# Reassigning PSUM banks for the expert units and the state-space section, with the matching waits on the PE, ACT and DVE queues

A Trainium2 kernel in raw Bass, reviewed for correctness before it was run.

## The reference

~~~python
import numpy as np
import jax
import jax.numpy as jnp
def _softmax(x, axis=-1):
    return jax.nn.softmax(x, axis=axis)
def _gelu(x):
    return jax.nn.gelu(x, approximate=True)
def _silu(x):
    return jax.nn.silu(x)
def _sigmoid(x):
    return jax.nn.sigmoid(x)
def _layernorm(x, axis=-1, eps=1e-05):
    m = jnp.mean(x, axis=axis, keepdims=True)
    v = jnp.var(x, axis=axis, keepdims=True)
    return (x - m) / jnp.sqrt(v + eps)
def _scatter_add(tgt, idx, src, axis=0):
    return tgt.at[idx].add(src)
def _segment_sum(src, seg, n):
    return jax.ops.segment_sum(src, seg, n)
kernel_name = 'mk_macaron_d1_jaxref_r8_510dfc'
def setup_inputs(seed: int=0):
    np.random.seed(seed)
    _w = jnp.asarray
    def _L0_attn_setup():
        import jax, jax.numpy as jnp
        import numpy as np
        D_MODEL = 256
        EXPAND = 2
        D_INNER = EXPAND * D_MODEL
        D_SSM = D_INNER
        D_STATE = 128
        NGROUPS = 1
        HEADDIM = 64
        NHEADS = D_SSM // HEADDIM
        D_CONV = 4
        CHUNK = 32
        CONV_DIM = D_SSM + 2 * NGROUPS * D_STATE
        D_IN_PROJ = 2 * D_INNER + 2 * NGROUPS * D_STATE + NHEADS
        EPS = 1e-05
        def silu(x):
            return x * jax.nn.sigmoid(x)
        def softplus(x):
            return jnp.log1p(jnp.exp(-jnp.abs(x))) + jnp.maximum(x, 0)
        def segsum(x):
            T = x.shape[-1]
            xe = jnp.broadcast_to(x[..., :, None], x.shape + (T,))
            mask_lo = jnp.tril(jnp.ones((T, T), dtype=bool), k=-1)
            xe = jnp.where(mask_lo, xe, 0.0)
            s = jnp.cumsum(xe, axis=-2)
            mask = jnp.tril(jnp.ones((T, T), dtype=bool), k=0)
            return jnp.where(mask, s, -jnp.inf)
        def ssd(x, A, B, C, chunk_size):
            b, s, h, p = x.shape
            c = s // chunk_size
            resh = lambda m: m.reshape((b, c, chunk_size) + m.shape[2:])
            x, A, B, C = (resh(x), resh(A), resh(B), resh(C))
            A = jnp.transpose(A, (0, 3, 1, 2))
            A_cumsum = jnp.cumsum(A, axis=-1)
            L = jnp.exp(segsum(A))
            Y_diag = jnp.einsum('bclhn,bcshn,bhcls,bcshp->bclhp', C, B, L, x)
            decay_states = jnp.exp(A_cumsum[..., -1:] - A_cumsum)
            states = jnp.einsum('bclhn,bhcl,bclhp->bchpn', B, decay_states, x)
            init = jnp.zeros_like(states[:, :1])
            states = jnp.concatenate([init, states], axis=1)
            A_last = jnp.pad(A_cumsum[:, :, :, -1], ((0, 0), (0, 0), (1, 0)))
            decay_chunk = jnp.exp(segsum(A_last))
            new_states = jnp.einsum('bhzc,bchpn->bzhpn', decay_chunk, states)
            states, final_state = (new_states[:, :-1], new_states[:, -1])
            state_decay_out = jnp.exp(A_cumsum)
            Y_off = jnp.einsum('bclhn,bchpn,bhcl->bclhp', C, states, state_decay_out)
            Y = (Y_diag + Y_off).reshape(b, s, h, p)
            return (Y, final_state)
        key = jax.random.key(seed)
        ks = jax.random.split(key, 8)
        u = jax.random.normal(ks[0], (2, 512, D_MODEL), dtype=jnp.float32)
        W_in = jax.random.normal(ks[1], (D_MODEL, D_IN_PROJ), dtype=jnp.float32) * D_MODEL ** (-0.5)
        conv_w = jax.random.uniform(ks[2], (D_CONV, CONV_DIM), dtype=jnp.float32, minval=-0.1, maxval=0.1)
        conv_b = jnp.zeros((CONV_DIM,), dtype=jnp.float32)
        dt = jnp.exp(jax.random.uniform(ks[3], (NHEADS,)) * (np.log(0.1) - np.log(0.001)) + np.log(0.001))
        dt = jnp.clip(dt, 0.0001)
        dt_bias = dt + jnp.log(jnp.expm1(dt))
        A_log = jnp.log(jax.random.uniform(ks[4], (NHEADS,), minval=1.0, maxval=16.0))
        D = jnp.ones((NHEADS,), dtype=jnp.float32)
        norm_scale = jnp.ones((D_SSM,), dtype=jnp.float32)
        W_out = jax.random.normal(ks[5], (D_INNER, D_MODEL), dtype=jnp.float32) * D_INNER ** (-0.5)
        return {'u': u, 'W_in': W_in, 'conv_w': conv_w, 'conv_b': conv_b, 'dt_bias': dt_bias, 'A_log': A_log, 'D': D, 'norm_scale': norm_scale, 'W_out': W_out}
    _L0_attn_in = _L0_attn_setup()
    def _L0_ffn_setup():
        import jax, jax.numpy as jnp
        import numpy as np
        from functools import partial
        SEQ, BATCH, HIDDEN = (256, 4, 256)
        FFN = 176
        N_EXPERTS = 8
        TOP_K = 2
        EPS = 1e-20
        key = jax.random.key(seed)
        k0, k1, k2, k3 = jax.random.split(key, 4)
        x = jax.random.normal(k0, (SEQ, BATCH, HIDDEN), dtype=jnp.float32)
        wg = jax.random.normal(k1, (N_EXPERTS, HIDDEN), dtype=jnp.float32) * 0.02
        w1 = jax.random.normal(k2, (N_EXPERTS, HIDDEN, 2 * FFN), dtype=jnp.float32) * 0.02
        w2 = jax.random.normal(k3, (N_EXPERTS, FFN, HIDDEN), dtype=jnp.float32) * 0.02
        return {'x': x, 'wg': wg, 'w1': w1, 'w2': w2}
    _L0_ffn_in = _L0_ffn_setup()
    _d = {'L0_attn_u': _L0_attn_in['u'], 'L0_attn_W_in': _L0_attn_in['W_in'], 'L0_attn_conv_w': _L0_attn_in['conv_w'], 'L0_attn_conv_b': _L0_attn_in['conv_b'], 'L0_attn_dt_bias': _L0_attn_in['dt_bias'], 'L0_attn_A_log': _L0_attn_in['A_log'], 'L0_attn_D': _L0_attn_in['D'], 'L0_attn_norm_scale': _L0_attn_in['norm_scale'], 'L0_attn_W_out': _L0_attn_in['W_out'], 'L0_ffn_wg': _L0_ffn_in['wg'], 'L0_ffn_w1': _L0_ffn_in['w1'], 'L0_ffn_w2': _L0_ffn_in['w2']}
    _x0 = _d['L0_attn_u']
    _d['L0_attn_u'] = jax.random.normal(jax.random.fold_in(jax.random.key(seed), 1), (4, 256, 256), dtype=_x0.dtype)
    del _x0
    return _d
def reference(L0_attn_u, L0_attn_W_in, L0_attn_conv_w, L0_attn_conv_b, L0_attn_dt_bias, L0_attn_A_log, L0_attn_D, L0_attn_norm_scale, L0_attn_W_out, L0_ffn_wg, L0_ffn_w1, L0_ffn_w2):
    def _L0_attn_ref(u, W_in, conv_w, conv_b, dt_bias, A_log, D, norm_scale, W_out):
        import jax, jax.numpy as jnp
        import numpy as np
        D_MODEL = 256
        EXPAND = 2
        D_INNER = EXPAND * D_MODEL
        D_SSM = D_INNER
        D_STATE = 128
        NGROUPS = 1
        HEADDIM = 64
        NHEADS = D_SSM // HEADDIM
        D_CONV = 4
        CHUNK = 32
        CONV_DIM = D_SSM + 2 * NGROUPS * D_STATE
        D_IN_PROJ = 2 * D_INNER + 2 * NGROUPS * D_STATE + NHEADS
        EPS = 1e-05
        def silu(x):
            return x * jax.nn.sigmoid(x)
        def softplus(x):
            return jnp.log1p(jnp.exp(-jnp.abs(x))) + jnp.maximum(x, 0)
        def segsum(x):
            T = x.shape[-1]
            xe = jnp.broadcast_to(x[..., :, None], x.shape + (T,))
            mask_lo = jnp.tril(jnp.ones((T, T), dtype=bool), k=-1)
            xe = jnp.where(mask_lo, xe, 0.0)
            s = jnp.cumsum(xe, axis=-2)
            mask = jnp.tril(jnp.ones((T, T), dtype=bool), k=0)
            return jnp.where(mask, s, -jnp.inf)
        def ssd(x, A, B, C, chunk_size):
            b, s, h, p = x.shape
            c = s // chunk_size
            resh = lambda m: m.reshape((b, c, chunk_size) + m.shape[2:])
            x, A, B, C = (resh(x), resh(A), resh(B), resh(C))
            A = jnp.transpose(A, (0, 3, 1, 2))
            A_cumsum = jnp.cumsum(A, axis=-1)
            L = jnp.exp(segsum(A))
            Y_diag = jnp.einsum('bclhn,bcshn,bhcls,bcshp->bclhp', C, B, L, x)
            decay_states = jnp.exp(A_cumsum[..., -1:] - A_cumsum)
            states = jnp.einsum('bclhn,bhcl,bclhp->bchpn', B, decay_states, x)
            init = jnp.zeros_like(states[:, :1])
            states = jnp.concatenate([init, states], axis=1)
            A_last = jnp.pad(A_cumsum[:, :, :, -1], ((0, 0), (0, 0), (1, 0)))
            decay_chunk = jnp.exp(segsum(A_last))
            new_states = jnp.einsum('bhzc,bchpn->bzhpn', decay_chunk, states)
            states, final_state = (new_states[:, :-1], new_states[:, -1])
            state_decay_out = jnp.exp(A_cumsum)
            Y_off = jnp.einsum('bclhn,bchpn,bhcl->bclhp', C, states, state_decay_out)
            Y = (Y_diag + Y_off).reshape(b, s, h, p)
            return (Y, final_state)
        b, s, _ = u.shape
        zxbcdt = u @ W_in
        z, xBC, dt = jnp.split(zxbcdt, [D_INNER, D_INNER + D_SSM + 2 * NGROUPS * D_STATE], axis=-1)
        xp = jnp.pad(xBC, ((0, 0), (D_CONV - 1, 0), (0, 0)))
        conv = conv_b
        for i in range(D_CONV):
            conv = conv + xp[:, i:i + s, :] * conv_w[i]
        xBC = silu(conv)
        x, B, C = jnp.split(xBC, [D_SSM, D_SSM + NGROUPS * D_STATE], axis=-1)
        x = x.reshape(b, s, NHEADS, HEADDIM)
        dt = softplus(dt + dt_bias)
        A = -jnp.exp(A_log)
        Bh = jnp.broadcast_to(B[:, :, None, :], (b, s, NHEADS, D_STATE))
        Ch = jnp.broadcast_to(C[:, :, None, :], (b, s, NHEADS, D_STATE))
        y, _final = ssd(x * dt[..., None], A * dt, Bh, Ch, CHUNK)
        y = y + x * D[None, None, :, None]
        y = y.reshape(b, s, D_SSM)
        y = y * silu(z)
        var = jnp.mean(jnp.square(y), axis=-1, keepdims=True)
        y = y * jax.lax.rsqrt(var + EPS) * norm_scale
        return y @ W_out
    def _L0_ffn_ref(x, wg, w1, w2):
        import jax, jax.numpy as jnp
        import numpy as np
        from functools import partial
        SEQ, BATCH, HIDDEN = (256, 4, 256)
        FFN = 176
        N_EXPERTS = 8
        TOP_K = 2
        EPS = 1e-20
        S, B, H = x.shape
        T = B * S
        xt = jnp.transpose(x, (1, 0, 2)).reshape(T, H)
        logits = xt @ wg.T
        scores = jax.nn.softmax(logits, axis=-1)
        topk_w, topk_i = jax.lax.top_k(scores, TOP_K)
        topk_w = topk_w / (jnp.sum(topk_w, axis=-1, keepdims=True) + EPS)
        C = jnp.zeros((T, N_EXPERTS), dtype=xt.dtype)
        C = C.at[jnp.arange(T)[:, None], topk_i].add(topk_w)
        def step(acc, inputs):
            w1e, w2e, ce = inputs
            h = xt @ w1e
            a, b = jnp.split(h, 2, axis=-1)
            y = jax.nn.silu(a) * b @ w2e
            return (acc + ce[:, None] * y, None)
        out0 = jnp.zeros((T, H), dtype=xt.dtype)
        out, _ = jax.lax.scan(step, out0, (w1, w2, C.T))
        return jnp.transpose(out.reshape(B, S, H), (1, 0, 2))
    x = L0_attn_u
    x = x + 0.5 * _L0_ffn_ref(_layernorm(x, axis=-1), L0_ffn_wg, L0_ffn_w1, L0_ffn_w2)
    x = x + _L0_attn_ref(_layernorm(x, axis=-1), L0_attn_W_in, L0_attn_conv_w, L0_attn_conv_b, L0_attn_dt_bias, L0_attn_A_log, L0_attn_D, L0_attn_norm_scale, L0_attn_W_out)
    x = x + 0.5 * _L0_ffn_ref(_layernorm(x, axis=-1), L0_ffn_wg, L0_ffn_w1, L0_ffn_w2)
    return x
_drawn_inputs = setup_inputs
def setup_inputs(seed=0):
    import zlib
    import numpy as np
    out = dict(_drawn_inputs(seed))
    spreads = {'L0_attn_conv_b': (0.0, 0.1), 'L0_attn_D': (1.0, 0.2), 'L0_attn_norm_scale': (1.0, 0.2)}
    factors = {'L0_attn_dt_bias': 8.0,
     'L0_attn_A_log': 8.0,
     'L0_ffn_wg': 8.0,
     'L0_ffn_w1': 7.758,
     'L0_ffn_w2': 7.747}
    for name, (base, spread) in spreads.items():
        noise = np.random.default_rng([zlib.crc32(name.encode()), seed]).standard_normal(out[name].shape)
        drawn = base * np.exp(spread * noise) if base else spread * noise
        out[name] = jnp.asarray(drawn.astype(out[name].dtype))
    for name, factor in factors.items():
        out[name] = (out[name] * factor).astype(out[name].dtype)
    return out
~~~

## The kernel before

This version failed with a data race:

~~~text
PsumBankConflict: PSUM bank conflict (core 0): PE WRITE(bank4) and the earlier DVE READ(bank4) both use PSUM bank 4, partitions 0-31, and nothing orders them: the earlier instruction is DVE instruction #98 and engine PE is only synchronized with DVE instructions through #97. Two engines may not access one 2048-byte PSUM bank within the same 32-partition quadrant at the same time, reads included and whether or not their bytes overlap (here partitions 0-127 on DVE and 0-127 on PE): the bank is one single-ported RAM per partition and the hardware does not arbitrate. On trn2 the NEFF runs to completion and NRT reports TRAINIUM_NC_ERROR_TYPE_PSUM_COLLISION (NRT_EXEC_COMPLETED_WITH_ERR, code 1004), a colliding read can return corrupted data and a colliding Activation or DVE write is mostly dropped; measured for every pairing of a PE write, an Activation read or write and a DVE read or write in one block, clean across quadrants and across banks. Order the two with a semaphore wait, or put them on different banks. (neuron-cc's scheduler fences such pairs, in a pass concourse does not run; Tile serializes the accesses to each PSUM bank.)
Prior Instruction I-5388 : DVE TensorCopy wait:S[y_psum]>=1 out=[dt.float32@yo_set:[[768, 128], [1, 256]]] in=[dt.float32@bank4_set:[[512, 128], [1, 256]]]  update:S[y_ready]++1
[cut]
~~~

Parts that the change does not touch are left out, as marked.

~~~python
from contextlib import ExitStack
import numpy as np
import concourse.bass as bass
from concourse import mybir
F32 = mybir.dt.float32
F32R = mybir.dt.float32r
BF16 = mybir.dt.bfloat16
I32 = mybir.dt.int32
U32 = mybir.dt.uint32
ALU = mybir.AluOpType
ACT = mybir.ActivationFunctionType
AX = mybir.AxisListType
P = 128
XG = 6
YB = 3
BIG = 4096.0
ROUND = 12582912.0
EPS = 1e-5
TOPK_EPS = 1e-20
ATANH = [1.0 / (2 * i + 1) for i in range(8)]
class Chain:
    def __init__(self, sem):
# ... lines 23 to 26 left out
def build(nc, u_in, w_in, conv_w, conv_b, dt_bias, a_log, d_skip, norm_scale, w_out, wg_t, w1, w2, out):
    T, D = u_in.shape
    NT = T // P
    KD = D // P
    E, _, FF = w1.shape
    F = FF // 2
    FH = F // 2
    DI = w_out.shape[0]
    KI = DI // P
    NHEADS = a_log.shape[1]
    HD = DI // NHEADS
    CONVD = conv_w.shape[1]
    NC = CONVD // P
    TAPS = conv_w.shape[2]
    NPROJ = w_in.shape[1]
    SEQ = 2 * P
    NH = T // 512
    UNITS = 2 * NT + E - 1
    TK = 2 * NT
    EG = 2
    NWG = E // EG
    NW2 = 2
    xn_dram = nc.dram_tensor("xn_rows", (T, D), F32, kind="Internal").ap()
    y_dram = nc.dram_tensor("y_rows", (2 * T, D), F32, kind="Internal").ap()
    ctx = ExitStack()
    with ctx:
        def sb(name, shape, dt=F32):
            return ctx.enter_context(nc.sbuf_tensor(name, shape, dt))
        def sem(name):
            return ctx.enter_context(nc.semaphore(name))
        W1F, W2F = E * KD * FF, E * 2 * D
        x_sb = sb("x_sb", [P, NT, D])
        w1h = sb("w1h", [P, W1F], F32R)
        w2h = sb("w2h", [FH, W2F], F32R)
        winh = sb("winh", [P, KD, NPROJ], F32R)
        wouth = sb("wouth", [P, KI, D], F32R)
        def landing(name, shape):
            with nc.sbuf_tensor(name + "s", shape, F32) as raw:
                pass
            return raw, sb(name + "l", shape, F32R)
        w1s, w1l = landing("w1", [P, W1F])
        w2s, w2l = landing("w2", [FH, W2F])
        wins, winl = landing("win", [P, KD, NPROJ])
        wouts, woutl = landing("wout", [P, KI, D])
        ident = sb("ident", [P, P])
        tri = sb("tri", [P, P])
        after = sb("after", [P, P])
# ... lines 74 to 106 left out
        dsk = sb("dsk", [P, NHEADS])
        nsc = sb("nsc", [P, KI])
        ssq = sb("ssq", [P, NT])
        vy = sb("vy", [P, NT])
        ry = sb("ry", [P, NT])
        with nc.sbuf_tensor("xn", [P, NT, D], F32) as xn:
            pass
        xdt = sb("xdt", [P, 2, DI])
        yg = sb("yg", [P, 2, DI])
        with ExitStack() as ffn:
            def fb(name, shape, dt=F32):
                return ffn.enter_context(nc.sbuf_tensor(name, shape, dt))
# ... lines 119 to 140 left out
            g = fb("g", [P, 2, F])
            gth = fb("gth", [FH, 2, 2, P], F32R)
            gtl = fb("gtl", [FH, 2, 2, P], F32R)
            yo = fb("yo", [P, YB, D])
        conv = sb("conv", [P, NC, T])
        sz = sb("sz", [P, NT, DI])
        with nc.sbuf_tensor("xTh", [P, NT, KD, P], F32R) as xTh, nc.sbuf_tensor("xTl", [P, NT, KD, P], F32R) as xTl:
# ... lines 148 to 153 left out
        dtu = sb("dtu", [P, NT, NHEADS])
        dtr = sb("dtr", [P, NT, NHEADS])
        dts = sb("dts", [P, NT, NHEADS])
        dtq = sb("dtq", [P, NT, NHEADS])
        dtp = sb("dtp", [P, NT, NHEADS])
        dtv = sb("dtv", [P, NT, NHEADS])
        da = sb("da", [P, NT, NHEADS])
        ecum = sb("ecum", [P, NT, NHEADS])
        eend = sb("eend", [P, NT, NHEADS])
        dec = sb("dec", [P, NHEADS, P])
        cbm = sb("cbm", [P, 2, P])
        xs = sb("xs", [P, DI])
        xd = sb("xd", [P, DI])
        xde = sb("xde", [P, DI])
        btok = sb("btok", [P, P])
        state = sb("state", [P, DI])
        y1 = sb("y1", [P, DI])
        yf = sb("yf", [P, DI])
        ysq = sb("ysq", [P, DI])
        yth = sb("yth", [P, KI, P], F32R)
        ytl = sb("ytl", [P, KI, P], F32R)
        bank = [ctx.enter_context(nc.psum_tensor(f"bank{i}", [P, 512], F32)) for i in range(8)]
        tp = [bank[0], bank[1]]
        ps_xt = [bank[0][:, 0:D], bank[0][:, D:2 * D]]
        ps_gt = [bank[1][0:FH, 0:2 * P], bank[1][0:FH, 2 * P:4 * P]]
        ps_h = [bank[2][:, 0:FF], bank[3][:, 0:FF]]
        ps_y = [bank[4][:, 0:D], bank[4][:, D:2 * D]]
        ps_log = bank[5][:, 0:NT * E].rearrange("p (t e) -> p t e", t=NT)
        ps_rank = bank[6][:, 0:NT * E].rearrange("p (t e) -> p t e", t=NT)
        ps_cnt = bank[7][:, 0:E]
        ps_tab = bank[5][:, 128:128 + 2 * UNITS]
        ld_x = [sem(f"ld_x{i}") for i in range(2)]
        ld_wg = sem("ld_wg")
        ld_small = sem("ld_small")
        ld_w1 = [sem(f"ld_w1_{i}") for i in range(NWG)]
        ld_w2 = [sem(f"ld_w2_{i}") for i in range(NW2)]
        ld_win = sem("ld_win")
        ld_wout = sem("ld_wout")
        consts = sem("consts")
        w_hi = sem("w_hi")
        w_lo = sem("w_lo")
        wout_scaled = sem("wout_scaled")
        dve_own = sem("dve_own")
        act_own = sem("act_own")
        pool_own = sem("pool_own")
        var_ready = sem("var_ready")
        rstd_ready = sem("rstd_ready")
        xn_ready = sem("xn_ready")
        xn_stored = sem("xn_stored")
        xt_psum = sem("xt_psum")
# ... lines 204 to 221 left out
        gt_psum = sem("gt_psum")
        gth_ready = sem("gth_ready")
        gtl_ready = sem("gtl_ready")
        y_psum = sem("y_psum")
        y_ready = sem("y_ready")
        y_stored = [sem(f"y_stored{i}") for i in range(YB)]
        y_back = [sem(f"y_back{i}") for i in range(4)]
        x_done = sem("x_done")
        out_stored = sem("out_stored")
        proj_psum = sem("proj_psum")
        tap_ready = sem("tap_ready")
        conv_sum = sem("conv_sum")
        conv_ready = sem("conv_ready")
        z_psum = sem("z_psum")
        z_ready = sem("z_ready")
        dt_psum = sem("dt_psum")
        dt_in = sem("dt_in")
        dt_exp = sem("dt_exp")
        a_exp = sem("a_exp")
        da_ready = sem("da_ready")
        cum_psum = sem("cum_psum")
        cum_exp = sem("cum_exp")
        xtok_psum = sem("xtok_psum")
        btok_psum = sem("btok_psum")
        cb_psum = sem("cb_psum")
        seg_in = sem("seg_in")
        seg_psum = sem("seg_psum")
        xs_ready = sem("xs_ready")
        btok_ready = sem("btok_ready")
        dec_ready = sem("dec_ready")
        cbm_ready = sem("cbm_ready")
        mm_ready = sem("mm_ready")
        xdt_ready = sem("xdt_ready")
        xd_ready = sem("xd_ready")
        xde_ready = sem("xde_ready")
        ydiag_psum = sem("ydiag_psum")
        state_psum = sem("state_psum")
        state_ready = sem("state_ready")
        yoff_psum = sem("yoff_psum")
        yd_used = sem("yd_used")
        yf_ready = sem("yf_ready")
        yg_ready = sem("yg_ready")
        ssq_ready = sem("ssq_ready")
        vy_ready = sem("vy_ready")
        ry_ready = sem("ry_ready")
        yt_psum = sem("yt_psum")
        yth_ready = sem("yth_ready")
        ytl_ready = sem("ytl_ready")
        o_psum = sem("o_psum")
        o_used = sem("o_used")
        N_CONST = 10
        N_SMALL = 6
        block = ctx.enter_context(nc.Block())
        @block.sync
        def _(sp):
            xv = u_in.rearrange("(t p) d -> p t d", p=P)
            half = NT // 2
            for i in range(2):
                sp.dma_start(x_sb[:, i * half:(i + 1) * half, :], xv[:, i * half:(i + 1) * half, :])\
                  .then_inc(ld_x[i], 16)
            sp.dma_start(wgt[:, :, :], wg_t.rearrange("(k p) e -> p k e", p=P)).then_inc(ld_wg, 16)
            w1v = w1.rearrange("e (k p) f -> p e k f", p=P)
            w1sv = w1s[:, :].rearrange("p (e k f) -> p e k f", e=E, k=KD)
            for i in range(NWG):
                for e in range(i * EG, (i + 1) * EG):
                    sp.dma_start(w1sv[:, e, :, :], w1v[:, e, :, :]).then_inc(ld_w1[i], 16)
            w2v = w2.rearrange("e (j p) d -> p e j d", p=FH)
            w2sv = w2s[:, :].rearrange("p (e j d) -> p e j d", e=E, j=2)
            for e in range(E):
# ... lines 291 to 317 left out
            for t in range(NT):
                sp.wait_ge(x_done, NT + t + 1)
                sp.dma_start(out[t * P:(t + 1) * P, :], x_sb[:, t, :]).then_inc(out_stored, 16)
            sp.wait_ge(out_stored, 16 * NT)
        @block.gpsimd
        def _(pool):
            own = Chain(pool_own)
            def select(dst, fill, compare, pattern, base, mult):
                pool.affine_select(out=dst, in_=dst, compare_op=compare, fill=fill, base=base,
                                   pattern=pattern, channel_multiplier=mult).then_inc(consts, 1)
            own.add(pool.memset(ident[:, :], 0.0))
            own.add(pool.memset(tri[:, :], 1.0))
            own.add(pool.memset(after[:, :], 1.0))
# ... lines 331 to 334 left out
            pool.wait_ge(pool_own, own.n)
            select(ident[:, :], 1.0, ALU.not_equal, [[-1, P]], 0, 1)
            select(tri[:, :], 0.0, ALU.is_ge, [[1, P]], 0, -1)
            select(after[:, :], 0.0, ALU.is_gt, [[-1, P]], 0, 1)
            select(before16[:, :], 0.0, ALU.is_gt, [[1, P]], 0, -1)
            iota = dict(allow_small_or_imprecise_dtypes=True)
            pool.iota(lanes[:, :], pattern=[[1, P]], base=0, channel_multiplier=0, **iota).then_inc(consts, 1)
            tkv = tokid[:, :].rearrange("p (c t) -> p c t", c=2)
# ... lines 343 to 381 left out
            def skip_input(t):
                pool.wait_ge(xs_ready, t + 1)
                if t >= 1:
                    pool.wait_ge(yd_used, t)
# ... lines 386 to 389 left out
                if t % 2 == 0:
                    pool.wait_ge(xdt_ready, t + 1)
                    if t >= 2:
                        pool.wait_ge(state_psum, t // 2)
                    pool.tensor_tensor(xde[:, :].rearrange("p (h d) -> p h d", h=NHEADS),
                                       xdt[:, t % 2, :].rearrange("p (h d) -> p h d", h=NHEADS),
                                       eend[:, t, :].unsqueeze(2).broadcast_to([P, NHEADS, HD]), ALU.mult)\
                        .then_inc(xde_ready, 1)
            def y_deviation(t):
                pool.wait_ge(vy_ready, t + 1)
                pool.tensor_tensor(ry[:, t:t + 1], vy[:, t:t + 1], mhalf[:, 0:1], ALU.pow)\
                    .then_inc(ry_ready, 1)
            deviations(0)
# ... lines 403 to 417 left out
        def _(act):
            def turned(q, i):
                act.wait_ge(xt_psum, 4 * q + i + 1)
                dst = (xTh if q == 1 else xT)[:, 2 * i:2 * i + 2, :, :].rearrange("p t k n -> p (t k n)")
                act.activation(dst, tp[i % 2][:, :], ACT.Copy).then_inc(xt_ready, 1)
            def gate(f):
                act.wait_ge(gate_in, f + 1)
                act.activation(ge[:, :, :], gl[:, :, :], ACT.Exp).then_inc(gate_exp, 1)
            def unit_x(f, s):
                u = f * UNITS + s
                act.wait_ge(uxt_psum, u + 1)
                if u >= 2:
                    act.wait_ge(h_ready, u - 1)
                act.activation(uxh[:, u % 2, :, :].rearrange("p k n -> p (k n)"), ps_xt[u % 2], ACT.Copy)\
                    .then_inc(uxh_ready, 1)
            def unit_silu(f, s):
# ... lines 434 to 438 left out
            def unit_g(f, s):
                u = f * UNITS + s
                act.wait_ge(gt_psum, u + 1)
                if u >= 2:
                    act.wait_ge(y_psum, u - 1)
                act.activation(gth[:, u % 2, :, :].rearrange("p k n -> p (k n)"), ps_gt[u % 2], ACT.Copy)\
                    .then_inc(gth_ready, 1)
            def moe(f):
# ... lines 447 to 459 left out
            for i in range(NWG):
                act.wait_ge(ld_w1[i], 16 * EG)
                act.activation(w1h[:, i * seg:(i + 1) * seg], w1s[:, i * seg:(i + 1) * seg], ACT.Copy)\
                    .then_inc(w_hi, 1)
            seg = E // NW2 * 2 * D
            for i in range(NW2):
                act.wait_ge(ld_w2[i], 16 * (E // NW2))
                act.activation(w2h[:, i * seg:(i + 1) * seg], w2s[:, i * seg:(i + 1) * seg], ACT.Copy)\
                    .then_inc(w_hi, 1)
            act.wait_ge(ld_win, 16)
            act.activation(winh[:, :, :], wins[:, :, :], ACT.Copy).then_inc(w_hi, 1)
            act.wait_ge(wout_scaled, KI)
            act.activation(wouth[:, :, :], wouts[:, :, :], ACT.Copy).then_inc(w_hi, 1)
            moe(0)
            for i in range(4):
                turned(1, i)
            for c in range(NC):
                for h in range(NH):
                    n = NH * c + h
                    act.wait_ge(proj_psum, n + 1)
                    act.activation(conv[:, c, 512 * h:512 * (h + 1)], bank[2 + n % 2][:, :], ACT.Copy,
                                   scale=cwt[:, c, TAPS - 1:TAPS]).then_inc(tap_ready, 1)
                for h in range(NH):
                    n = NH * c + h
                    act.wait_ge(conv_sum, n + 1)
                    part = conv[:, c, 512 * h:512 * (h + 1)]
                    act.activation(part, part, ACT.Silu, bias=cbt[:, c:c + 1]).then_inc(conv_ready, 1)
            for t in range(NT):
                act.wait_ge(z_psum, t + 1)
                act.activation(sz[:, t, :], bank[2 + t % 2][:, :], ACT.Silu).then_inc(z_ready, 1)
            act.wait_ge(dt_in, 1)
            act.activation(dtu[:, :, :], dta[:, :, :], ACT.Exp).then_inc(dt_exp, 1)
            act.activation(aexp[:, :], alog[:, :], ACT.Exp).then_inc(a_exp, 1)
            act.wait_ge(cum_psum, 2)
            act.activation(ecum[:, :, :].rearrange("p t h -> p (t h)"), bank[5][:, 64:128], ACT.Exp)\
                .then_inc(cum_exp, 1)
            act.activation(eend[:, :, :].rearrange("p t h -> p (t h)"), bank[5][:, 128:192], ACT.Exp)\
                .then_inc(cum_exp, 1)
            def front(t):
                act.wait_ge(xtok_psum, t + 1)
                if t >= 1:
                    act.wait_ge(xd_ready, t)
                act.activation(xs[:, :], bank[0][:, :], ACT.Copy).then_inc(xs_ready, 1)
                if t % 2 == 0:
                    act.wait_ge(btok_psum, t // 2 + 1)
                    if t >= 2:
                        act.wait_ge(state_psum, t // 2)
                    act.activation(btok[:, :], bank[1][:, 0:P], ACT.Copy).then_inc(btok_ready, 1)
                for i in range(2):
                    act.wait_ge(seg_psum, 2 * t + i + 1)
                    if t >= 1:
                        act.wait_ge(mm_ready, t)
                    hh = NHEADS // 2
                    act.activation(dec[:, i * hh:(i + 1) * hh, :].rearrange("p h l -> p (h l)"),
                                   bank[2 + i][:, :], ACT.Exp).then_inc(dec_ready, 1)
            def mid(t):
                if t % 2 == 0:
                    act.wait_ge(state_psum, t // 2 + 1)
                    if t >= 2:
                        act.wait_ge(yoff_psum, t // 2)
                    act.activation(state[:, :], bank[7][:, :], ACT.Copy).then_inc(state_ready, 1)
                act.wait_ge(yg_ready, t + 1)
                if t >= 1:
                    act.wait_ge(ssq_ready, t)
                act.activation(ysq[:, :], yg[:, t % 2, :], ACT.Square, accum_out=ssq[:, t:t + 1])\
                    .then_inc(ssq_ready, 1)
            def back(t):
                act.wait_ge(yt_psum, t + 1)
                if t >= 1:
                    act.wait_ge(o_psum, t)
                act.activation(yth[:, :, :].rearrange("p k n -> p (k n)"), bank[5][:, :], ACT.Copy)\
                    .then_inc(yth_ready, 1)
            front(0)
            for t in range(NT + 1):
                if t + 1 < NT:
                    front(t + 1)
                if t < NT:
                    mid(t)
                if t >= 1:
                    back(t - 1)
            for i in range(4):
                turned(2, i)
            gate(1)
            moe(1)
        @block.tensor
        def _(pe):
            def turn(q, i):
# ... lines 547 to 551 left out
                for j in range(2):
                    for k in range(KD):
                        last = pe.transpose(tp[i % 2][:, (j * KD + k) * P:(j * KD + k + 1) * P],
                                            xn[:, 2 * i + j, k * P:(k + 1) * P], ident[:, :])
                last.then_inc(xt_psum, 1)
            def split3(out_ap, pairs, **kw):
                last = None
                n = len(pairs)
                for a in range(3):
                    for i, (lh, ll, rh, rl) in enumerate(pairs):
                        l, r = ((lh, rh), (lh, rl), (ll, rh))[a]
                        last = pe.matmul(out_ap, l, r, start=(a == 0 and i == 0), stop=(a == 2 and i == n - 1))
                return last
            def route(f):
# ... lines 566 to 574 left out
                pe.wait_ge(mask_ready, f + 1)
                pe.matmul(ps_rank, before16[:, :], m16[:, NT - 1:2 * NT - 1, :], start=True, stop=False)
                for d in range(1, NT):
                    last = pe.matmul(ps_rank, ones16[:, :], m16[:, NT - 1 - d:2 * NT - 1 - d, :],
# ... lines 579 to 588 left out
            def unit_turn_x(f, s):
# ... lines 590 to 594 left out
                for k in range(KD):
                    last = pe.transpose(ps_xt[u % 2][:, k * P:(k + 1) * P], xg[:, u % XG, k * P:(k + 1) * P],
                                        ident[:, :])
                last.then_inc(uxt_psum, 1)
            def unit_up(f, s, e):
# ... lines 600 to 604 left out
                b = u % 2
                pairs = []
                for k in range(KD):
                    at = e * (KD * FF) + k * FF
                    pairs.append((uxh[:, b, k, :], uxl[:, b, k, :],
                                  w1h[:, bass.ds(at, FF)], w1l[:, bass.ds(at, FF)]))
                split3(ps_h[b], pairs).then_inc(h_ready, 1)
            def unit_turn_g(f, s):
                u = f * UNITS + s
# ... lines 614 to 617 left out
                for j in range(2):
                    last = pe.transpose(ps_gt[u % 2][:, j * P:(j + 1) * P], g[:, u % 2, j * FH:(j + 1) * FH],
                                        ident[:, :])
                last.then_inc(gt_psum, 1)
            def unit_down(f, s, e):
# ... lines 623 to 627 left out
                b = u % 2
                pairs = []
                for j in range(2):
                    at = e * (2 * D) + j * D
                    pairs.append((gth[:, b, j, :], gtl[:, b, j, :],
                                  w2h[:, bass.ds(at, D)], w2l[:, bass.ds(at, D)]))
                split3(ps_y[b], pairs).then_inc(y_psum, 1)
            def moe(f):
                unit_turn_x(f, 0)
# ... lines 637 to 660 left out
            for c in range(NC):
                for h in range(NH):
# ... lines 663 to 667 left out
                    col = DI + c * P
                    pairs = [(winh[:, k, col:col + P], winl[:, k, col:col + P],
                              xTh[:, 4 * h:4 * h + 4, k, :], xTl[:, 4 * h:4 * h + 4, k, :]) for k in range(KD)]
                    split3(bank[2 + n % 2][:, :].rearrange("p (t n) -> p t n", t=4), pairs).then_inc(proj_psum, 1)
            for t in range(NT):
                pairs = [(xTh[:, t, k, :], xTl[:, t, k, :], winh[:, k, DI + CONVD:NPROJ],
                          winl[:, k, DI + CONVD:NPROJ]) for k in range(KD)]
                last = split3(bank[5][:, t * NHEADS:(t + 1) * NHEADS], pairs)
            last.then_inc(dt_psum, 1)
            for t in range(NT):
                if t < 2:
                    pe.wait_ge(conv_sum, NC * NH - 1 + t)
                else:
                    pe.wait_ge(z_ready, t - 1)
                pairs = [(xTh[:, t, k, :], xTl[:, t, k, :], winh[:, k, 0:DI], winl[:, k, 0:DI])
                         for k in range(KD)]
                split3(bank[2 + t % 2][:, :], pairs).then_inc(z_psum, 1)
            pe.wait_ge(da_ready, 1)
            daf = da[:, :, :].rearrange("p t h -> p (t h)")
            pe.matmul(bank[5][:, 64:128], tri[:, :], daf, start=True, stop=True).then_inc(cum_psum, 1)
            pe.matmul(bank[5][:, 128:192], after[:, :], daf, start=True, stop=True).then_inc(cum_psum, 1)
            def front(t):
                if t == 0:
                    pe.wait_ge(conv_ready, NC * NH)
                if t >= 1:
                    pe.wait_ge(xs_ready, t)
                    pe.wait_ge(xdt_ready, t)
                tok = slice(t * P, (t + 1) * P)
                for c in range(KI):
                    last = pe.transpose(bank[0][:, c * P:(c + 1) * P], conv[:, c, tok], ident[:, :])
                last.then_inc(xtok_psum, 1)
                if t % 2 == 0:
                    if t >= 2:
                        pe.wait_ge(btok_ready, t // 2)
                    pe.transpose(bank[1][:, 0:P], conv[:, KI, tok], ident[:, :]).then_inc(btok_psum, 1)
                if t >= 1:
                    pe.wait_ge(cbm_ready, t)
                pe.matmul(bank[1][:, P:2 * P], conv[:, KI, tok], conv[:, KI + 1, tok], start=True, stop=True)\
                    .then_inc(cb_psum, 1)
                pe.wait_ge(seg_in, t + 1)
                hh = NHEADS // 2
                for i in range(2):
                    if t >= 1:
                        pe.wait_ge(dec_ready, 2 * t - 1 + i)
                    else:
                        pe.wait_ge(z_ready, NT - 1 + i)
                    pe.matmul(bank[2 + i][:, :], after[:, :],
                              segm[:, t % 2, i * hh:(i + 1) * hh, :].rearrange("p h l -> p (h l)"),
                              start=True, stop=True).then_inc(seg_psum, 1)
            def mid(t):
                tok = slice(t * P, (t + 1) * P)
                if t % 2 == 0:
                    pe.wait_ge(xde_ready, t // 2 + 1)
                    pe.wait_ge(btok_ready, t // 2 + 1)
                    if t >= 2:
                        pe.wait_ge(state_ready, t // 2)
                    pe.matmul(bank[7][:, :], btok[:, :], xde[:, :], start=True, stop=True)\
                        .then_inc(state_psum, 1)
                else:
                    pe.wait_ge(state_ready, t // 2 + 1)
                    if t >= 2:
                        pe.wait_ge(yf_ready, t // 2)
                    pe.matmul(bank[6][:, :], conv[:, KI + 1, tok], state[:, :], start=True, stop=True)\
                        .then_inc(yoff_psum, 1)
                pe.wait_ge(mm_ready, t + 1)
                pe.wait_ge(xdt_ready, t + 1)
                if t >= 1:
                    pe.wait_ge(yd_used, t)
                for h in range(NHEADS):
                    last = pe.matmul(bank[4][:, h * HD:(h + 1) * HD], mm[:, t % 2, h, :],
                                     xdt[:, t % 2, h * HD:(h + 1) * HD], start=True, stop=True)
                last.then_inc(ydiag_psum, 1)
            def back(t):
                pe.wait_ge(yg_ready, t + 1)
                if t >= 1:
                    pe.wait_ge(yth_ready, t)
                    pe.wait_ge(ytl_ready, t)
                else:
                    pe.wait_ge(cum_exp, 2)
                for k in range(KI):
                    last = pe.transpose(bank[5][:, k * P:(k + 1) * P], yg[:, t % 2, k * P:(k + 1) * P],
                                        ident[:, :])
                last.then_inc(yt_psum, 1)
                pe.wait_ge(yth_ready, t + 1)
                pe.wait_ge(ytl_ready, t + 1)
                if t >= 1:
                    pe.wait_ge(o_used, t)
                pairs = [(yth[:, k, :], ytl[:, k, :], wouth[:, k, :], woutl[:, k, :]) for k in range(KI)]
                split3(bank[1][:, 2 * P:4 * P], pairs).then_inc(o_psum, 1)
            front(0)
            for t in range(NT + 1):
                if t + 1 < NT:
                    front(t + 1)
                if t < NT:
                    mid(t)
                if t >= 1:
                    back(t - 1)
            for i in range(4):
                turn(2, i)
            route(1)
            moe(1)
        @block.vector
        def _(dve):
            own = Chain(dve_own)
            def settle():
                dve.wait_ge(dve_own, own.n)
            def normalise(q):
                for t in range(NT):
                    if q == 0 and t % (NT // 2) == 0:
                        dve.wait_ge(ld_x[t // (NT // 2)], 16)
                    own.add(dve.bn_stats(st[:, t, :], x_sb[:, t, :]))
                settle()
                for t in range(NT):
# ... lines 781 to 784 left out
                for t in range(NT):
                    dve.tensor_scalar(xn[:, t, :], x_sb[:, t, :], mv[:, t, 0:1], rstd[:, t:t + 1],
                                      ALU.subtract, ALU.mult).then_inc(xn_ready, 1)
            def route(f):
# ... lines 789 to 876 left out
            def unit_x(f, s):
                u = f * UNITS + s
                dve.wait_ge(uxh_ready, u + 1)
                if u >= 2:
                    dve.wait_ge(h_ready, u - 1)
                dve.tensor_tensor(uxl[:, u % 2, :, :].rearrange("p k n -> p (k n)"), ps_xt[u % 2],
                                  uxh[:, u % 2, :, :].rearrange("p k n -> p (k n)").bitcast(F32),
                                  ALU.subtract).then_inc(uxl_ready, 1)
# ... lines 885 to 891 left out
            def unit_g(f, s):
                u = f * UNITS + s
                dve.wait_ge(gth_ready, u + 1)
                if u >= 2:
                    dve.wait_ge(y_psum, u - 1)
                dve.tensor_tensor(gtl[:, u % 2, :, :].rearrange("p k n -> p (k n)"), ps_gt[u % 2],
                                  gth[:, u % 2, :, :].rearrange("p k n -> p (k n)").bitcast(F32),
                                  ALU.subtract).then_inc(gtl_ready, 1)
            def unit_y(f, s):
                u = f * UNITS + s
                dve.wait_ge(y_psum, u + 1)
                if u >= YB:
                    dve.wait_ge(y_stored[u % YB], 16 * (u // YB))
                dve.tensor_copy(yo[:, u % YB, :], ps_y[u % 2]).then_inc(y_ready, 1)
            def moe(f):
                unit_x(f, 0)
# ... lines 908 to 916 left out
                for c in range(2):
                    if c == 1:
                        settle()
                    for t in range(NT):
                        dve.wait_ge(y_back[t // (NT // 4)], 32 * (f + 1))
                        ins = dve.scalar_tensor_tensor(out=x_sb[:, t, :], in0=yin[:, c, t, :],
                                                       scalar=cw[:, c, t:t + 1], in1=x_sb[:, t, :],
                                                       op0=ALU.mult, op1=ALU.add)
                        if c == 0:
# ... lines 926 to 943 left out
            dve.wait_ge(ld_small, 16 * N_SMALL)
            for k in range(KI):
                dve.tensor_scalar(wouts[:, k, :], wouts[:, k, :], nsc[:, k:k + 1], None, ALU.mult)\
                   .then_inc(wout_scaled, 1)
# ... lines 948 to 959 left out
            for c in range(NC):
                for h in range(NH):
                    n = NH * c + h
                    dve.wait_ge(tap_ready, n + 1)
                    src = bank[2 + n % 2][:, :].rearrange("p (b s) -> p b s", b=spans)
                    dst = conv[:, c, 512 * h:512 * (h + 1)].rearrange("p (b s) -> p b s", b=spans)
                    for back in range(1, TAPS):
                        ins = dve.scalar_tensor_tensor(out=dst[:, :, back:SEQ], in0=src[:, :, 0:SEQ - back],
# ... lines 968 to 987 left out
            settle()
            own.add(dve.tensor_tensor(dtq[:, :, :], dts[:, :, :], dts[:, :, :], ALU.mult))
            settle()
            own.add(dve.tensor_scalar(dtp[:, :, :], dtq[:, :, :], ATANH[-1], None, ALU.mult))
            settle()
            for coef in ATANH[-2:0:-1]:
                own.add(dve.scalar_tensor_tensor(out=dtp[:, :, :], in0=dtp[:, :, :], scalar=coef,
                                                 in1=dtq[:, :, :], op0=ALU.add, op1=ALU.mult))
                settle()
            own.add(dve.scalar_tensor_tensor(out=dtr[:, :, :], in0=dtp[:, :, :], scalar=1.0, in1=dts[:, :, :],
                                             op0=ALU.add, op1=ALU.mult))
            own.add(dve.tensor_scalar(dta[:, :, :], dtx[:, :, :], 0.0, None, ALU.max))
            settle()
            own.add(dve.scalar_tensor_tensor(out=dtv[:, :, :], in0=dtr[:, :, :], scalar=2.0, in1=dta[:, :, :],
                                             op0=ALU.mult, op1=ALU.add))
            settle()
            dve.wait_ge(a_exp, 1)
            dve.scalar_tensor_tensor(out=da[:, :, :], in0=dtv[:, :, :], scalar=-1.0,
                                     in1=aexp[:, :].unsqueeze(1).broadcast_to(v), op0=ALU.mult, op1=ALU.mult)\
               .then_inc(da_ready, 1)
            def heads(a):
                return a.rearrange("p (h d) -> p h d", h=NHEADS)
            def front(t):
                dve.wait_ge(xtok_psum, t + 1)
                if t >= 2:
                    dve.wait_ge(ydiag_psum, t - 1)
                    if t % 2 == 0:
                        dve.wait_ge(xde_ready, t // 2)
                dve.tensor_tensor(heads(xdt[:, t % 2, :]), heads(bank[0][:, :]),
                                  dtv[:, t, :].unsqueeze(2).broadcast_to([P, NHEADS, HD]), ALU.mult)\
                   .then_inc(xdt_ready, 1)
                dve.wait_ge(cb_psum, t + 1)
                if t >= 2:
                    dve.wait_ge(mm_ready, t - 1)
                dve.tensor_tensor(cbm[:, t % 2, :], bank[1][:, P:2 * P], tri[:, :], ALU.mult)\
                   .then_inc(cbm_ready, 1)
                dve.wait_ge(cbm_ready, t + 1)
                dve.wait_ge(dec_ready, 2 * t + 2)
                dve.tensor_tensor(mm[:, t % 2, :, :], dec[:, :, :],
                                  cbm[:, t % 2, :].unsqueeze(1).broadcast_to([P, NHEADS, P]), ALU.mult)\
                   .then_inc(mm_ready, 1)
            def mid(t):
                dve.wait_ge(ydiag_psum, t + 1)
                dve.wait_ge(xd_ready, t + 1)
                if t >= 1:
                    dve.wait_ge(yg_ready, t)
                dve.tensor_tensor(y1[:, :], bank[4][:, :], xd[:, :], ALU.add).then_inc(yd_used, 1)
                if t % 2 == 1:
                    dve.wait_ge(yoff_psum, t // 2 + 1)
                    dve.tensor_tensor(heads(yf[:, :]), heads(bank[6][:, :]),
                                      ecum[:, t, :].unsqueeze(2).broadcast_to([P, NHEADS, HD]), ALU.mult)\
                       .then_inc(yf_ready, 1)
                    dve.wait_ge(yf_ready, t // 2 + 1)
                    dve.wait_ge(yd_used, t + 1)
                    own.add(dve.tensor_tensor(y1[:, :], y1[:, :], yf[:, :], ALU.add))
                    settle()
                else:
                    dve.wait_ge(yd_used, t + 1)
                if t >= 2:
                    dve.wait_ge(yt_psum, t - 1)
                    dve.wait_ge(ssq_ready, t - 1)
                dve.tensor_tensor(yg[:, t % 2, :], y1[:, :], sz[:, t, :], ALU.mult).then_inc(yg_ready, 1)
            def back(t):
                dve.wait_ge(ssq_ready, t + 1)
                dve.tensor_scalar(vy[:, t:t + 1], ssq[:, t:t + 1], 1.0 / DI, EPS, ALU.mult, ALU.add)\
                   .then_inc(vy_ready, 1)
                dve.wait_ge(yth_ready, t + 1)
                if t >= 1:
                    dve.wait_ge(o_psum, t)
                dve.tensor_tensor(ytl[:, :, :].rearrange("p k n -> p (k n)"), bank[5][:, :],
                                  yth[:, :, :].rearrange("p k n -> p (k n)").bitcast(F32), ALU.subtract)\
                   .then_inc(ytl_ready, 1)
                dve.wait_ge(o_psum, t + 1)
                dve.wait_ge(ry_ready, t + 1)
                dve.scalar_tensor_tensor(out=x_sb[:, t, :], in0=bank[1][:, 2 * P:4 * P], scalar=ry[:, t:t + 1],
                                         in1=x_sb[:, t, :], op0=ALU.mult, op1=ALU.add).then_inc(o_used, 1)
            front(0)
            for t in range(NT + 1):
                if t + 1 < NT:
                    front(t + 1)
                if t < NT:
                    mid(t)
                if t >= 1:
                    back(t - 1)
            dve.wait_ge(o_used, NT)
            normalise(2)
            route(1)
            moe(1)
_PRE = "L0_attn_"
def kernel(**inputs):
    import concourse.bacc as bacc
    from concourse.bass_utils import run_bass_kernel_spmd
    get = {k: np.asarray(v) for k, v in inputs.items()}
    u = get["L0_attn_u"]
    conv_w = get["L0_attn_conv_w"]
    row = lambda a: np.ascontiguousarray(a.reshape(1, -1))
    cols = lambda a: np.ascontiguousarray(a.reshape(-1, P).T)
    arrays = {
# ... lines 1086 to 1099 left out
    args = [nc.dram_tensor(n, a.shape, mybir.dt.from_np(a.dtype), kind="ExternalInput").ap()
            for n, a in arrays.items()]
    out = nc.dram_tensor("out", arrays["u"].shape, F32, kind="ExternalOutput").ap()
# ... lines 1103 to 1106 left out
~~~

## The change

The change removes places where two engines could touch one PSUM bank at the same time. Each double-buffered result of an expert unit (turned input, turned gate, output) gets a whole bank per parity instead of half of a shared one. In the state-space section the output projection moves from bank 1 to bank 7, and the chunk state shares bank 6 with the carried-state term under strict alternation. Where ACT and DVE both read one bank, DVE now waits for ACT's read, and the B transpose and the C·B product are announced by one semaphore.

~~~diff
--- before.py
+++ after.py
@@ -173,12 +173,12 @@
         yth = sb("yth", [P, KI, P], F32R)
         ytl = sb("ytl", [P, KI, P], F32R)
         bank = [ctx.enter_context(nc.psum_tensor(f"bank{i}", [P, 512], F32)) for i in range(8)]
         tp = [bank[0], bank[1]]
-        ps_xt = [bank[0][:, 0:D], bank[0][:, D:2 * D]]
-        ps_gt = [bank[1][0:FH, 0:2 * P], bank[1][0:FH, 2 * P:4 * P]]
+        ps_xt = [bank[0][:, 0:D], bank[1][:, 0:D]]
+        ps_gt = [bank[6][0:FH, 0:2 * P], bank[7][0:FH, 0:2 * P]]
         ps_h = [bank[2][:, 0:FF], bank[3][:, 0:FF]]
-        ps_y = [bank[4][:, 0:D], bank[4][:, D:2 * D]]
+        ps_y = [bank[4][:, 0:D], bank[5][:, 0:D]]
         ps_log = bank[5][:, 0:NT * E].rearrange("p (t e) -> p t e", t=NT)
         ps_rank = bank[6][:, 0:NT * E].rearrange("p (t e) -> p t e", t=NT)
         ps_cnt = bank[7][:, 0:E]
         ps_tab = bank[5][:, 128:128 + 2 * UNITS]
@@ -241,9 +241,8 @@
         da_ready = sem("da_ready")
         cum_psum = sem("cum_psum")
         cum_exp = sem("cum_exp")
         xtok_psum = sem("xtok_psum")
-        btok_psum = sem("btok_psum")
         cb_psum = sem("cb_psum")
         seg_in = sem("seg_in")
         seg_psum = sem("seg_psum")
         xs_ready = sem("xs_ready")
@@ -500,9 +499,9 @@
                 if t >= 1:
                     act.wait_ge(xd_ready, t)
                 act.activation(xs[:, :], bank[0][:, :], ACT.Copy).then_inc(xs_ready, 1)
                 if t % 2 == 0:
-                    act.wait_ge(btok_psum, t // 2 + 1)
+                    act.wait_ge(cb_psum, t + 1)
                     if t >= 2:
                         act.wait_ge(state_psum, t // 2)
                     act.activation(btok[:, :], bank[1][:, 0:P], ACT.Copy).then_inc(btok_ready, 1)
                 for i in range(2):
@@ -516,9 +515,9 @@
                 if t % 2 == 0:
                     act.wait_ge(state_psum, t // 2 + 1)
                     if t >= 2:
                         act.wait_ge(yoff_psum, t // 2)
-                    act.activation(state[:, :], bank[7][:, :], ACT.Copy).then_inc(state_ready, 1)
+                    act.activation(state[:, :], bank[6][:, :], ACT.Copy).then_inc(state_ready, 1)
                 act.wait_ge(yg_ready, t + 1)
                 if t >= 1:
                     act.wait_ge(ssq_ready, t)
                 act.activation(ysq[:, :], yg[:, t % 2, :], ACT.Square, accum_out=ssq[:, t:t + 1])\
@@ -695,14 +694,12 @@
                 tok = slice(t * P, (t + 1) * P)
                 for c in range(KI):
                     last = pe.transpose(bank[0][:, c * P:(c + 1) * P], conv[:, c, tok], ident[:, :])
                 last.then_inc(xtok_psum, 1)
+                if t >= 1:
+                    pe.wait_ge(cbm_ready, t)
                 if t % 2 == 0:
-                    if t >= 2:
-                        pe.wait_ge(btok_ready, t // 2)
-                    pe.transpose(bank[1][:, 0:P], conv[:, KI, tok], ident[:, :]).then_inc(btok_psum, 1)
-                if t >= 1:
-                    pe.wait_ge(cbm_ready, t)
+                    pe.transpose(bank[1][:, 0:P], conv[:, KI, tok], ident[:, :])
                 pe.matmul(bank[1][:, P:2 * P], conv[:, KI, tok], conv[:, KI + 1, tok], start=True, stop=True)\
                     .then_inc(cb_psum, 1)
                 pe.wait_ge(seg_in, t + 1)
                 hh = NHEADS // 2
@@ -719,15 +716,13 @@
                 if t % 2 == 0:
                     pe.wait_ge(xde_ready, t // 2 + 1)
                     pe.wait_ge(btok_ready, t // 2 + 1)
                     if t >= 2:
-                        pe.wait_ge(state_ready, t // 2)
-                    pe.matmul(bank[7][:, :], btok[:, :], xde[:, :], start=True, stop=True)\
+                        pe.wait_ge(yf_ready, t // 2)
+                    pe.matmul(bank[6][:, :], btok[:, :], xde[:, :], start=True, stop=True)\
                         .then_inc(state_psum, 1)
                 else:
                     pe.wait_ge(state_ready, t // 2 + 1)
-                    if t >= 2:
-                        pe.wait_ge(yf_ready, t // 2)
                     pe.matmul(bank[6][:, :], conv[:, KI + 1, tok], state[:, :], start=True, stop=True)\
                         .then_inc(yoff_psum, 1)
                 pe.wait_ge(mm_ready, t + 1)
                 pe.wait_ge(xdt_ready, t + 1)
@@ -752,9 +747,9 @@
                 pe.wait_ge(ytl_ready, t + 1)
                 if t >= 1:
                     pe.wait_ge(o_used, t)
                 pairs = [(yth[:, k, :], ytl[:, k, :], wouth[:, k, :], woutl[:, k, :]) for k in range(KI)]
-                split3(bank[1][:, 2 * P:4 * P], pairs).then_inc(o_psum, 1)
+                split3(bank[7][:, 0:D], pairs).then_inc(o_psum, 1)
             front(0)
             for t in range(NT + 1):
                 if t + 1 < NT:
                     front(t + 1)
@@ -1007,17 +1002,18 @@
                .then_inc(da_ready, 1)
             def heads(a):
                 return a.rearrange("p (h d) -> p h d", h=NHEADS)
             def front(t):
-                dve.wait_ge(xtok_psum, t + 1)
+                dve.wait_ge(xs_ready, t + 1)
                 if t >= 2:
                     dve.wait_ge(ydiag_psum, t - 1)
                     if t % 2 == 0:
                         dve.wait_ge(xde_ready, t // 2)
                 dve.tensor_tensor(heads(xdt[:, t % 2, :]), heads(bank[0][:, :]),
                                   dtv[:, t, :].unsqueeze(2).broadcast_to([P, NHEADS, HD]), ALU.mult)\
                    .then_inc(xdt_ready, 1)
                 dve.wait_ge(cb_psum, t + 1)
+                dve.wait_ge(btok_ready, t // 2 + 1)
                 if t >= 2:
                     dve.wait_ge(mm_ready, t - 1)
                 dve.tensor_tensor(cbm[:, t % 2, :], bank[1][:, P:2 * P], tri[:, :], ALU.mult)\
                    .then_inc(cbm_ready, 1)
@@ -1058,9 +1054,9 @@
                                   yth[:, :, :].rearrange("p k n -> p (k n)").bitcast(F32), ALU.subtract)\
                    .then_inc(ytl_ready, 1)
                 dve.wait_ge(o_psum, t + 1)
                 dve.wait_ge(ry_ready, t + 1)
-                dve.scalar_tensor_tensor(out=x_sb[:, t, :], in0=bank[1][:, 2 * P:4 * P], scalar=ry[:, t:t + 1],
+                dve.scalar_tensor_tensor(out=x_sb[:, t, :], in0=bank[7][:, 0:D], scalar=ry[:, t:t + 1],
                                          in1=x_sb[:, t, :], op0=ALU.mult, op1=ALU.add).then_inc(o_used, 1)
             front(0)
             for t in range(NT + 1):
                 if t + 1 < NT:
~~~

## The check

The check is the build for the chip, then a run in the instruction-level simulator with its race detector on. The run must end, and the outputs must be finite and agree with the reference within bounds. The ways it can end:

A. it passes
B. a data race: two accesses to the same memory (SBUF, PSUM or DRAM) that nothing orders, a PSUM bank conflict among them
C. a semaphore race: a wait that different increments can meet, or an increment or clear that is not ordered with a wait and can change what the wait sees
D. deadlock or hang: instructions wait on each other for ever, whether the build finds the cycle, the simulator stops, or the run times out
E. NaN or inf turns up in an output or on the way
F. wrong values: finite, but they differ from the reference by more than the check allows
G. a read of memory that was never written or still holds another tile's data, or an access out of bounds
H. the build refuses the kernel: no space, an operand or instruction that the hardware rules do not allow, or a check of the builder such as low-precision accumulation
I. the chip stops the program with an error

## The review, before the run

Sizes: T=1024, NT=8, D=256, FF=352, FH=88, DI=512, UNITS=23. Only part of the text is shown, so hidden waits are judged by what the visible counts require. The earlier run stopped at unit 0's `yo` copy, so it proves nothing about attention or the second expert pass.

**Expert units.**
- `ps_y` is now bank 4 or 5 by `u % 2`. PE writing u=1 no longer meets DVE's copy of u=0. Reuse at u+2 needs only the byte-level wait that the old halves already needed.
- `ps_xt` (banks 0/1) and `ps_gt` (banks 6/7) follow the same pattern. ACT reads first, and DVE waits on `uxh_ready` or `gth_ready`, so the two reads are ordered.
- Banks 5, 6 and 7 also hold `ps_log`/`ps_tab`, `ps_rank` and `ps_cnt`. Routing precedes the gate work in DVE's program, and PE's gate turn depends on DVE's gate, so the first unit comes after those reads. The second pass starts at u=23, which is odd, so bank 5 comes first; the same chain covers it.
- Moving from experts to attention, `turn(1)` uses `xn` rows that DVE writes after the `yo` copies. That covers the dt matmul into bank 5.

**Bank 0.** ACT copies `xs`, then DVE waits `xs_ready, t + 1` before `xdt`. PE waits `xs_ready, t` and `xdt_ready, t` before rewriting. Ordered.

**Bank 1.** PE waits `cbm_ready, t`, then transposes B on even t, then runs C·B with `cb_psum`. PE completes in order, so that increment covers the transpose. ACT reads B after `cb_psum, t + 1`. DVE waits `btok_ready, t // 2 + 1` before `cbm`. At t=2, `cbm_ready` 2 implies `btok_ready` 1, so dropping PE's direct `btok_ready` wait loses nothing. `start=True` clears bits in the bank, not the transposed data, as the Trainium skill's PSUM page states.

**Bank 6.** On even t PE writes the state and ACT reads it. On odd t PE waits `state_ready, t // 2 + 1`, writes the carried term, and DVE reads it with `yf_ready`. The next even t waits `yf_ready, t // 2`: 1 at t=2, 2 at t=4, 3 at t=6. Four increments come from t=1,3,5,7. No gap.

**Bank 7.** PE waits `o_used, t` for t≥1 and DVE reads after `o_psum`. There is no other attention user.

**Banks 2–5.**
- Segment matmuls wait `dec_ready, 2 * t - 1 + i`, or `z_ready` 7 and 8 at t=0.
- Bank 4 waits `yd_used`.
- Bank 5 waits `cum_exp` 2, then `yth_ready`/`ytl_ready`; DVE reads after ACT.

**Deadlock.**
- DVE `front(t)` already depended on ACT `front(t)` through `dec_ready, 2 * t + 2`. Waiting for `xs_ready` earlier closes no cycle: `xs(t)` needs `xd_ready` t, hence `yd_used` t-1 from an earlier DVE round.
- `btok(t)` needs `cb_psum` t+1, hence `cbm_ready` t from DVE `front(t-1)`.
- PE `mid(t)` waiting on `yf_ready` looks back to DVE `mid(t-1)`. PE's intervening `back(t-2)` already waits on DVE work later than that.

**SBUF reuse.**
- `xdt`, `yg`, `mm`, `xde`, `btok`, `state`, `xd` and `y1` each have a matching reader wait.
- `xn` overlays `xdt`/`yg`; `normalise(2)` follows `o_used, NT`.
- `btok_psum` has no remaining visible use.

**Numerics.** Masks, decay directions, chunk-state scaling and the atanh series match the reference. The decay exponents are never positive, so the large `A_log` decays to zero instead of overflowing.

**Least trust.** The hidden attention waits deserve it: Pool's writes of `segm` in the region near `xTh`/`xTl`, Pool's queue order, and the `xTl` reads of `tp`. The earlier run never reached them, and a missing order there would be a data race or a hang. Every visible bank pair closes.

Chances: A 0.62, B 0.14, C 0.02, D 0.06, E 0.02, F 0.09, G 0.03, H 0.01, I 0.01.

Forecast: A.

## The result

The version passed the check.

## Why

The shown failure was in the expert units. The tool named a DVE copy waiting on `S[y_psum]>=1`, reading `bank4_set:[[512, 128], [1, 256]]`, against an unordered PE write of bank 4. A count of one makes that copy unit 0's. Both `ps_y` parities were halves of bank 4, so different bytes gave no protection. Now unit 0 uses bank 4 and unit 1 uses bank 5. `ps_xt` and `ps_gt` are split the same way. The order at u+2, when a bank returns, sits in lines left out above; the pass shows that it exists.

**Bank 0.** ACT copies `xs` and DVE builds `xdt` from the same bank. DVE now waits `dve.wait_ge(xs_ready, t + 1)`. With the old `xtok_psum` wait, nothing printed would order the two reads, and reads collide too.

**Bank 1.** It holds the B transpose and the C·B product.
- PE waits `pe.wait_ge(cbm_ready, t)` before both, and only the second increments `cb_psum`. ACT therefore starts its `btok` read after PE's last write. The old `btok_psum` let ACT read while PE wrote C·B.
- DVE's `dve.wait_ge(btok_ready, t // 2 + 1)` places the `cbm` read after ACT's.
- Removing PE's own `btok_ready` wait is safe. At t=2, `cbm_ready` of 2 follows DVE's t=0 product, which had waited for `btok_ready` of 1.

**Bank 7.** The output projection left bank 1.
- In the old layout, PE's `front(3)` waited `cbm_ready` of 3. DVE raises that in `front(2)`, ahead of its `back(0)` read of the projection, so nothing printed ordered PE's write after that read.
- Leaving the state in bank 7 would have been a similar slip. PE's `mid(2)` has no printed wait on DVE's final read in `back(0)`; `o_used` of 1 is first awaited in `back(1)`. This variant was not run.

**Bank 6.** State and carried term alternate.
- ACT's state read is closed by `pe.wait_ge(state_ready, t // 2 + 1)` on odd t.
- DVE's read is closed by `pe.wait_ge(yf_ready, t // 2)` on even t: 1, 2 and 3 at t=2, 4 and 6, matched by increments at t=1, 3 and 5.
- The `yf_ready` wait has a second cover. PE's `back(0)` already waits `ytl_ready` of 1, which DVE raises after the t=1 product.

**Progress.** DVE already needed ACT's `dec_ready, 2 * t + 2` in the same `front(t)`. Waiting earlier for `xs_ready` asks for something ACT issues before that. ACT's `xs` needs `xd_ready` of t, from the previous trip, so no cycle forms.

**Not settled.** Only the bank-4 conflict has a run behind it. The other conflicts of the old layout are read from code, since that run stopped at the first. Which of the other moves were strictly needed was not run.

## On a chip

The Trainium skill's page on activation tables says that ScalarE evaluates functions such as `Exp` from piecewise cubics, and gives 400 units in the last place as the error bound of the shipped exp fit, so the margin of the numeric check on silicon remains open. No chip run is shown, and nothing shown says how closely the simulator models those tables.

## The review in hindsight

The review forecast A and was right. The deciding step was walking each bank with its readers, and the strongest part was bank 1: "At t=2, `cbm_ready` 2 implies `btok_ready` 1, so dropping PE's direct `btok_ready` wait loses nothing." That removed wait was the most suspicious edit, and a transitive order closes it. The review also saw that the earlier run proved nothing about attention or the second expert pass, and kept weight on B for that reason.

One gap is real but harmless. For the move from experts to attention it worked out bank 5 and stopped there, and its paragraph on bank 7 ends "There is no other attention user." Banks 6 and 7 had just become `ps_gt`, and with 23 units the last turned gates lie in bank 6 (u=22) and bank 7 (u=21). Their last DVE reads are the `gtl` subtractions, which precede unit 22's `yo` copy in DVE's program order, since the outputs of units 21 and 22 are computed from them. They are therefore covered by the same `xn` argument used for bank 5, and that sentence should have named banks 6 and 7 too, along with bank 4, which holds unit 22's output.

## What to carry to other kernels

When a PSUM bank conflict is fixed by moving results, redo the table of every bank: all writers, all readers, and the wait between each pair, reads against reads included. The Trainium skill's PSUM page says that two engines using one bank and quadrant at the same time collide even when their bytes are disjoint, so splitting a bank's columns into halves does not double-buffer it. When a direct wait is dropped, write out the chain that replaces it with counts for a particular trip. A detector that stops at its first conflict says nothing about later banks, so check the handover between phases as well.
